# A change to a kernel

A Trainium2 kernel in Tile. Each change is traced through the code before it is run; then its result is given, and at the end why.

## The inputs

The reference program's inputs, by name, type and shape:

~~~text
L0_attn_x: float32 [4, 2048, 512]
L0_attn_input_weights: float32 [512, 512]
L0_attn_xis: float32 [512]
L0_attn_proj_matrix: float32 [512, 512]
L0_ffn_router_w: float32 [512, 64]
L0_ffn_gate_w: float32 [64, 512, 256]
L0_ffn_up_w: float32 [64, 512, 256]
L0_ffn_down_w: float32 [64, 256, 512]
L0_ffn_shared_gate_w: float32 [512, 256]
L0_ffn_shared_up_w: float32 [512, 256]
L0_ffn_shared_down_w: float32 [256, 512]
~~~

## The kernel

This version passes the check below.

~~~python
from contextlib import ExitStack
import concourse.bass as bass
import concourse.tile as tile
from concourse import mybir
from concourse.bass import ts
from concourse.masks import make_identity, make_upper_triangular
from concourse._compat import with_exitstack
FP = mybir.dt.float32
FPR = mybir.dt.float32r
I32 = mybir.dt.int32
AF = mybir.ActivationFunctionType
ALU = mybir.AluOpType
AX = mybir.AxisListType
PSUM = bass.MemoryType.PSUM
DRAM = bass.MemoryType.DRAM
P = 128
T = 8192
H = 512
R = 512
E = 64
I = 256
G = 8
EG = E // G
TG = 4
K = 8
CAP = 256
SCALE = 2.5
EPS = 1e-5
TB = 512
NB = T // TB
NS = TB // P
KC = H // P
RC = R // P
IC = I // P
NH = CAP // P
SLOTS4 = 40
UT = TB // 2
GAP = 5
NCH = T // P
TE = 4
TPAD = T + CAP
XW = H + E + 1
NEG = -1.0e30
TAKEN = -3.0e38
AFTER = mybir.DependencyInfo(mybir.DependencyClass.Sync, mybir.DependencyReason.DATA)
ORDER = mybir.DependencyInfo(mybir.DependencyClass.NoSync, mybir.DependencyReason.DATA)
@with_exitstack
def rfs_attention_moe_kernel(
    ctx: ExitStack,
    tc: tile.TileContext,
    x: bass.AP,
    iw: bass.AP,
    xis: bass.AP,
    proj: bass.AP,
    rw: bass.AP,
    gw: bass.AP,
    uw: bass.AP,
    dw: bass.AP,
    sgw: bass.AP,
    suw: bass.AP,
    sdw: bass.AP,
    out: bass.AP,
):
    nc = tc.nc
    xf = x.flatten_outer_dims()
    const = ctx.enter_context(tc.tile_pool(name="const", bufs=1))
    dram = ctx.enter_context(tc.tile_pool(name="dram", bufs=1, space=DRAM))
    ps_tr = ctx.enter_context(tc.tile_pool(name="ps_tr", bufs=2, space=PSUM))
    ps_mm = ctx.enter_context(tc.tile_pool(name="ps_mm", bufs=4, space=PSUM))
    ps_sm = ctx.enter_context(tc.tile_pool(name="ps_sm", bufs=2, space=PSUM))
    four = ctx.enter_context(tc.tile_pool(name="four", bufs=SLOTS4))
    rows = ctx.enter_context(tc.tile_pool(name="rows", bufs=4))
    rt = ctx.enter_context(tc.tile_pool(name="rt", bufs=1))
    act = ctx.enter_context(tc.tile_pool(name="act", bufs=4))
    def kib4(shape, name, dt=FPR):
        return four.tile(shape, dt, tag="four", name=name)
    xnw = dram.tile([TPAD, XW], FP, name="xnw")
    turned = dram.tile([NB // 2, 2, P, KC, TB], FP, name="turned")
    attn = dram.tile([NB // 2 * TB, H], FP, name="attn")
    upto = dram.tile([NCH * E, P], FP, name="upto")
    norms = dram.tile([NB + 1, TB], FP, name="norms")
    def upper(dst, src):
        return nc.scalar.copy(dst, src)
    def rest(dst, src, hi, on=nc.vector):
        return on.tensor_tensor(dst, src, hi.bitcast(FP), ALU.subtract)
    def products(ps, w, v, start, stop):
        n = len(w)
        for part, (a, b) in enumerate(((0, 0), (0, 1), (1, 0))):
            for c in range(n):
                last["pe"] = nc.tensor.matmul(
                    ps,
                    w[c][a],
                    v[c][b],
                    start=(start and part == 0 and c == 0),
                    stop=(stop and part == 2 and c == n - 1),
                )
        return last["pe"]
    def behind(a, b):
        tc.add_manual_dep(a.ins, b.ins.name, ORDER, reason="what a needs comes late")
    def in_turn(*group):
        for a in group:
            for b in last.get("pool", ()):
                behind(a, b)
        last["pool"] = group
    class Chunks:
        def __init__(self, n, name, dt=FPR, cols=TB):
            self.per = 1024 // cols
            self.t = [kib4([P, self.per, cols], name, dt) for _ in range(n // self.per)]
        def __getitem__(self, c):
            return self.t[c // self.per][:, c % self.per, :]
    def parts(pair, n, cols=slice(None)):
        hi, lo = pair
        return [(hi[c][:, cols], lo[c][:, cols]) for c in range(n)]
    def load_rows(src, name, at_once=2):
        xb = Chunks(NS, name, FP)
        for k, t in enumerate(xb.t):
            for s in range(0, 2, at_once):
                r0 = (2 * k + s) * P
                nc.sync.dma_start(
                    t[:, s : s + at_once, :],
                    src[r0 : r0 + at_once * P, :].rearrange("(s p) d -> p s d", p=P),
                )
        return xb
    def load_tokens(b):
        return load_rows(xf[ts(b, TB), :], "xb")
    def store_rows(b, k, xb):
        r0 = b * TB + k * UT
        return nc.sync.dma_start(
            out[r0 : r0 + UT, :].rearrange("(s p) d -> p s d", p=P), xb.t[k]
        )
    last = {}
    late_blocks = range(1, NB - 1, 2)
    last_stored = late_blocks[-1]
    wi = load_rows(iw, "wi", 1)
    ab = const.tile([P, RC], FP, name="ab")
    nc.sync.dma_start(ab, xis.rearrange("(c p) -> p c", p=P))
    pj = load_rows(proj, "pj")
    xbs = {0: load_tokens(0)}
    rw_sb = kib4([P, KC, E], "rw_sb", FP)
    nc.sync.dma_start(rw_sb, rw.rearrange("(c p) e -> p c e", p=P))
    def load_shared_gates():
        sgu = [kib4([P, KC, I], "sgu", FP) for _ in range(2)]
        for t, w in zip(sgu, (sgw, suw)):
            nc.sync.dma_start(t, w.rearrange("(c p) i -> p c i", p=P))
        return sgu
    def load_shared_down():
        sd = kib4([P, IC, H], "sd", FP)
        nc.sync.dma_start(sd, sdw.rearrange("(c p) h -> p c h", p=P))
        return sd
    xbs[1] = load_tokens(1)
    sgu = load_shared_gates()
    sd = load_shared_down()
    ident = const.tile([P, P], FP, name="ident")
    make_identity(nc, ident)
    ident_r = const.tile([P, P], FPR, name="ident_r")
    nc.gpsimd.tensor_copy(ident_r, ident)
    tri = kib4([P, P], "tri", FP)
    make_upper_triangular(nc, tri, 1.0, diag=True)
    tri_r = const.tile([P, P], FPR, name="tri_r")
    nc.gpsimd.tensor_copy(tri_r, tri)
    ones_r = const.tile([P, P], FPR, name="ones_r")
    nc.gpsimd.memset(tri, 1.0)
    nc.gpsimd.tensor_copy(ones_r, tri)
    earlier = const.tile([P, G, G], FP, name="earlier")
    nc.vector.memset(earlier, 1.0)
    nc.gpsimd.affine_select(
        out=earlier,
        in_=earlier,
        pattern=[[1, G], [-1, G]],
        compare_op=ALU.is_gt,
        fill=0.0,
        base=0,
        channel_multiplier=0,
    )
    slot_i = rt.tile([P, NH], I32, tag="we", name="slot_i", bufs=4)
    nc.gpsimd.iota(slot_i, pattern=[[P, NH]], base=0, channel_multiplier=1)
    slot = const.tile([P, NH], FP, name="slot")
    nc.gpsimd.tensor_copy(slot, slot_i)
    erow_i = kib4([P, E], "erow_i", I32)
    nc.gpsimd.iota(erow_i, pattern=[[1, E]], base=-E, channel_multiplier=0)
    erow = const.tile([P, E], FP, name="erow")
    nc.gpsimd.tensor_copy(erow, erow_i)
    taken = const.tile([P, E], FP, name="taken")
    nc.vector.memset(taken, 0.0)
    begun = [const.tile([P, NS, E], FP, name=f"begun{h}") for h in range(NH)]
    for t in begun:
        nc.gpsimd.memset(t, 0.0)
    zrow = rows.tile([P, XW], FP, tag="xw", name="zrow")
    nc.gpsimd.memset(zrow, 0.0)
    nc.gpsimd.memset(zrow[:, XW - 1 :], 1.0)
    for n in range(NH):
        nc.sync.dma_start(xnw[T + n * P : T + n * P + P, :], zrow)
    for n in range(NH):
        nc.sync.dma_start(out[T + n * P : T + n * P + P, :], zrow[:, :H])
    def inverse_root(y, v, on):
        a = rt.tile([P, NS], FP, tag="a", name="a", bufs=2)
        yi = y.bitcast(I32)
        nc.vector.tensor_scalar(yi, v.bitcast(I32), 1, None, ALU.logical_shift_right)
        last["seed"] = nc.vector.tensor_scalar(
            yi, yi, -1.0, float(0x5F3759DF), ALU.mult, ALU.add
        )
        for _ in range(3):
            on.tensor_tensor(a, y, v, ALU.mult)
            on.tensor_tensor(a, a, y, ALU.mult)
            on.tensor_scalar(a, a, -0.5, 1.5, ALU.mult, ALU.add)
            on.tensor_tensor(y, a, y, ALU.mult)
    SQ = 32
    padded = [const.tile([P, SQ], FP, name=f"padded{n}") for n in range(3)]
    for t in padded:
        nc.gpsimd.memset(t, 0.0)
    def as_row(n, cols):
        sq = rt.tile([P, SQ], FP, tag="sq", name="sq32", bufs=2)
        behind(nc.vector.transpose(sq, cols), last["rest"])
        row = norms[n].rearrange("(s k i) -> k s i", s=NS, i=SQ)
        for k in range(P // SQ):
            nc.sync.dma_start(row[k], sq[k * SQ : k * SQ + NS, :])
    def across(n):
        q = rt.tile([P, TB], FP, tag="q", name="q", bufs=3)
        nc.sync.dma_start(q, norms[n].partition_broadcast(P))
        return q
    def statistics(rows_of, after=NS * [None]):
        mv = rt.tile([P, NS, 2], FP, tag="mv", name="mv", bufs=2)
        for s in range(NS):
            st = rt.tile([P, 6], FP, tag="st", name="st", bufs=4)
            last["stats"] = nc.vector.bn_stats(st, rows_of[s])
            if after[s] is not None:
                behind(last["stats"], after[s])
            nc.vector.bn_aggr(mv[:, s, :], st)
        return mv
    def roots(b, mv, on=nc.gpsimd):
        ve = rt.tile([P, NS], FP, tag="ve", name="ve", bufs=2)
        nc.vector.tensor_scalar(ve, mv[:, :, 1], EPS, None, ALU.add)
        rstd = rt.tile([P, NS], FP, tag="rstd", name="rstd", bufs=2)
        inverse_root(rstd, ve, on)
        shift = rt.tile([P, NS], FP, tag="shift", name="shift", bufs=2)
        on.tensor_tensor(shift, mv[:, :, 0], rstd, ALU.mult)
        last["shift"] = on.tensor_scalar(shift, shift, -1.0, None, ALU.mult)
        q1 = rt.tile([P, NS], FP, tag="q1", name="q1", bufs=2)
        nc.gpsimd.tensor_tensor(q1, mv[:, :, 1], rstd, ALU.mult)
        nc.gpsimd.tensor_tensor(q1, q1, rstd, ALU.mult)
        nc.gpsimd.tensor_scalar(padded[b % 2][:, :NS], q1, -0.5 * H, None, ALU.mult)
        return rstd, shift
    def normalize(b, rstd, shift):
        xb = xbs[b]
        xw = [rows.tile([P, NH, XW], FP, tag="xw", name="xw") for _ in range(NS // NH)]
        for s in range(NS):
            normed_s = nc.scalar.activation(
                xw[s // NH][:, s % NH, :H],
                xb[s],
                AF.Identity,
                bias=shift[:, s : s + 1],
                scale=rstd[:, s : s + 1],
            )
            behind(normed_s, last["upper"])
        if b % 2:
            for k in range(TB // UT):
                store_rows(b, k, xb)
            del xbs[b]
        return xw
    def turn(src, name, pools=((ps_tr, "tr"),), after=None):
        hi = Chunks(KC, name + "_h")
        lo = Chunks(KC, name + "_l")
        for kc in range(KC):
            pool, tag = pools[kc % len(pools)]
            ps = pool.tile([P, TB], FP, tag=tag, name="ps_x")
            for s in range(NS):
                last["turn"] = nc.tensor.transpose(ps[:, ts(s, P)], src(s)[:, ts(kc, P)], ident)
                if after is not None:
                    behind(last["turn"], after)
                    after = None
            last["upper"] = upper(hi[kc], ps)
            last["rest"] = rest(lo[kc], ps, hi[kc])
        return hi, lo
    xTs = {}
    def look_up(b):
        xw = normed.pop(b)
        xT = turn(
            lambda s: xw[s // NH][:, s % NH, :],
            "xT",
            ((ps_tr, "tr"), (ps_sm, "sm")) if b else ((ps_mm, "mm"),),
            last["pe"],
        )
        if b % 2:
            for n, part in enumerate(xT):
                for k, t in enumerate(part.t):
                    nc.sync.dma_start(turned[b // 2, n, :, 2 * k : 2 * k + 2, :], t.bitcast(FP))
        yield
        pl = ps_sm.tile([P, TB], FP, tag="sm", name="ps_l")
        for n, v in enumerate(xT):
            for kc in range(KC):
                logits = nc.tensor.matmul(
                    pl,
                    rwp[:, kc].rearrange("p t e -> p (t e)"),
                    v[kc],
                    start=(n == 0 and kc == 0),
                    stop=(n == 1 and kc == KC - 1),
                )
                if n == 0 and kc == 0:
                    behind(logits, last["pe"])
        lt = act.tile([P, TB], FP, tag="t", name="lt")
        nc.scalar.copy(lt, pl)
        as_row(b, padded[b % 2])
        if b % 2 == 0:
            xTs[b] = xT
        yield
        pt = ps_sm.tile([P, NS, 2, E], FP, tag="sm", name="ps_lt")
        for s in range(NS):
            back = nc.tensor.transpose(
                pt[:, s].rearrange("p t e -> p (t e)"), lt[:, ts(s, P)], ident
            )
            if s == 0:
                behind(back, last["pe"])
        four_t = kib4([P, 4, NS, E], "lt4", FP)
        lg, lr, gt_t, eq_t = (four_t[:, k] for k in range(4))
        nc.scalar.copy(lr, pt[:, :, 1, :])
        nc.vector.tensor_tensor(lg, pt[:, :, 0, :], lr, ALU.add)
        for k, t in enumerate(xw):
            nc.scalar.activation(
                t[:, :, H : H + E], lg[:, k * NH : k * NH + NH, :], AF.Exp, scale=-1.0
            )
        yield
        gm = rt.tile([P, NS, G], FP, tag="gm", name="gm")
        nc.vector.tensor_reduce(
            gm, lg.rearrange("p s (g e) -> p s g e", e=EG), AX.X, ALU.max
        )
        other = gm.unsqueeze(2).to_broadcast([P, NS, G, G])
        own = gm.unsqueeze(3).to_broadcast([P, NS, G, G])
        gt, eq = (t.rearrange("p s (g h) -> p s g h", h=G) for t in (gt_t, eq_t))
        nc.vector.tensor_tensor(gt, other, own, ALU.is_gt)
        nc.vector.tensor_tensor(eq, other, own, ALU.is_equal)
        nc.vector.tensor_tensor(
            eq, eq, earlier.unsqueeze(1).to_broadcast([P, NS, G, G]), ALU.mult
        )
        nc.vector.tensor_tensor(gt, gt, eq, ALU.add)
        rank = rt.tile([P, NS, G], FP, tag="rank", name="rank")
        nc.vector.tensor_reduce(rank, gt, AX.X, ALU.add)
        pen = rt.tile([P, NS, G], FP, tag="pen", name="pen")
        nc.vector.tensor_scalar(pen, rank, float(TG), NEG, ALU.is_ge, ALU.mult)
        ml = lr
        nc.vector.tensor_tensor(
            ml.rearrange("p s (g e) -> p s g e", e=EG),
            lg.rearrange("p s (g e) -> p s g e", e=EG),
            pen.unsqueeze(3).to_broadcast([P, NS, G, EG]),
            ALU.add,
        )
        yield
        mr = gt_t
        top = rt.tile([P, NS, K], FP, tag="top", name="top", bufs=2)
        for s in range(NS):
            nc.vector.max(top[:, s, :], ml[:, s, :])
            nc.vector.match_replace(mr[:, s, :], top[:, s, :], ml[:, s, :], TAKEN)
        mask_r = rt.tile([P, NS, E], FPR, tag="mask", name="mask_r")
        nc.vector.tensor_scalar(mask_r, mr, TAKEN * 0.9, None, ALU.is_le)
        mask = mask_r.bitcast(FP)
        prior_r = rt.tile([P, NS, E], FPR, tag="prior", name="prior_r")
        prior = prior_r.bitcast(FP)
        nc.vector.tensor_copy(prior_r[:, 0, :], taken)
        for s in range(1, NS):
            nc.vector.tensor_tensor(
                prior_r[:, s, :], prior[:, s - 1, :], mask[:, s - 1, :], ALU.add
            )
        nc.vector.tensor_tensor(taken, prior[:, NS - 1, :], mask[:, NS - 1, :], ALU.add)
        yield
        yield
        pb = ps_sm.tile([P, NS, E], FP, tag="sm", name="ps_b")
        counted = nc.tensor.matmul(
            pb.rearrange("p s e -> p (s e)"),
            ones_r,
            prior_r.rearrange("p s e -> p (s e)"),
            start=True,
            stop=True,
        )
        behind(counted, last["pe"])
        pu = ps_sm.tile([P, NS // 2, P], FP, tag="sm", name="ps_u")
        for q in range(NS // 2):
            for part, (w, v) in enumerate(((mask_r, tri_r), (prior_r, ones_r))):
                nc.tensor.matmul(
                    pu[:, q, :],
                    w[:, 2 * q : 2 * q + 2, :].rearrange("p s e -> p (s e)"),
                    v,
                    start=part == 0,
                    stop=part == 1,
                )
        cu = rt.tile([P, NS // 2, P], FP, tag="cu", name="cu")
        nc.scalar.copy(cu, pu)
        nc.sync.dma_start(upto[ts(b, NS * E), :].rearrange("(q p) t -> p q t", p=P), cu)
        nc.scalar.activation(top, top, AF.Exp, scale=-1.0)
        nc.vector.tensor_scalar(top, top, 1.0, None, ALU.add)
        nc.vector.reciprocal(top, top)
        den = rt.tile([P, NS], FP, tag="den", name="den")
        nc.vector.tensor_reduce(den, top, AX.X, ALU.add)
        for k, t in enumerate(xw):
            nc.vector.tensor_scalar(
                t[:, :, H + E], den[:, k * NH : k * NH + NH], 1e-9, 1.0 / SCALE, ALU.max, ALU.mult
            )
            nc.sync.dma_start(
                xnw[b * TB + k * NH * P : b * TB + (k + 1) * NH * P, :].rearrange(
                    "(s p) d -> p s d", p=P
                ),
                t,
            )
        yield
        for h in range(NH):
            nc.vector.scalar_tensor_tensor(
                begun[h], pb, slot[:, h : h + 1], begun[h], ALU.is_le, ALU.add
            )
    def projected(v, rc, ps):
        products(ps, parts(pT, KC, ts(rc, P)), v, True, True)
    def exponent(dst, nsq, rc, ps):
        return nc.vector.scalar_tensor_tensor(
            dst, nsq, ab[:, rc : rc + 1], ps, ALU.mult, ALU.add
        )
    def gated(dst, g, u):
        nc.scalar.activation(dst, g, AF.Tanh, scale=0.5)
        nc.vector.scalar_tensor_tensor(dst, dst, 1.0, g, ALU.add, ALU.mult)
        nc.vector.scalar_tensor_tensor(dst, dst, 0.5, u, ALU.mult, ALU.mult)
    def feature(fT, v, nsq, rc, ps):
        f = act.tile([P, TB], FP, tag="t", name="f")
        projected(v, rc, ps)
        exponent(f, nsq, rc, ps)
        nc.scalar.activation(f, f, AF.Exp, scale=ab[:, rc : rc + 1])
        upper(fT[0][rc], f)
        last["dve"] = rest(fT[1][rc], f, fT[0][rc])
    def attended(po, fT, s, start):
        return products(po, parts(fT, RC, ts(s, P)), parts(fW, RC), start, True)
    def dense(b, xT, whole, w, rows_of):
        (sgu_h, sgu_l), (sd_h, sd_l) = w
        nsq = across(b) if whole else None
        hT = [kib4([P, IC, TB], "hT") for _ in range(2)]
        v = parts(xT, KC)
        for ic in range(IC):
            gu = []
            for n in range(2):
                ps = ps_mm.tile([P, TB], FP, tag="mm", name="ps_gu")
                wn = [(sgu_h[n][:, c, ts(ic, P)], sgu_l[n][:, c, ts(ic, P)]) for c in range(KC)]
                products(ps, wn, v, True, True)
                gu.append(ps)
            g, u = gu
            r = act.tile([P, TB], FP, tag="t", name="r")
            gated(r, g, u)
            upper(hT[0][:, ic, :], r)
            last["dve"] = rest(hT[1][:, ic, :], r, hT[0][:, ic, :])
            yield
        sds = [(sd_h[:, c, :], sd_l[:, c, :]) for c in range(IC)]
        xb, y = rows_of()
        done = []
        def shared(s, stop):
            po = ps_mm.tile([P, H], FP, tag="mm", name="ps_o")
            wn = [(hT[0][:, c, ts(s, P)], hT[1][:, c, ts(s, P)]) for c in range(IC)]
            products(po, wn, sds, True, stop)
            return po
        def finish(s, po):
            if y is not None:
                nc.vector.tensor_tensor(xb[s], xb[s], y[s], ALU.add)
            last["dve"] = nc.vector.tensor_tensor(xb[s], po, xb[s], ALU.add)
            done.append(s)
            if b == last_stored:
                r0 = b * TB + s * P
                nc.sync.dma_start(out[r0 : r0 + P, :], xb[s])
            elif s ^ 1 in done:
                store_rows(b, s // 2, xb)
        if whole:
            fT = Chunks(RC, "fT"), Chunks(RC, "fT")
            for rc in range(RC):
                ps = ps_mm.tile([P, TB], FP, tag="mm", name="ps_f")
                feature(fT, v, nsq, rc, ps)
                yield
        for s in range(NS):
            po = shared(s, not whole)
            if whole:
                attended(po, fT, s, False)
            finish(s, po)
            yield
    def fetch_block(b):
        xT = Chunks(KC, "xT_h"), Chunks(KC, "xT_l")
        for n, part in enumerate(xT):
            for k, t in enumerate(part.t):
                nc.sync.dma_start(t.bitcast(FP), turned[b // 2, n, :, 2 * k : 2 * k + 2, :])
        return xT
    def late_attention(blocks):
        blocks = list(blocks)
        nxt = fetch_block(blocks[0]), across(blocks[0])
        yield
        for n, b in enumerate(blocks):
            xu, nsq = nxt
            fT = Chunks(RC, "fU"), Chunks(RC, "fU")
            for rc in range(RC):
                ps = ps_sm.tile([P, TB], FP, tag="sm", name="ps_fu")
                feature(fT, parts(xu, KC), nsq, rc, ps)
                yield
            if n + 1 < len(blocks):
                nxt = fetch_block(blocks[n + 1]), across(blocks[n + 1])
            for s in range(NS):
                if s % 2 == 0:
                    yb = kib4([P, 2, H], "yb", FP)
                po = ps_sm.tile([P, H], FP, tag="sm", name="ps_y")
                attended(po, fT, s, True)
                last["dve"] = nc.vector.tensor_copy(yb[:, s % 2, :], po)
                if "down" in last:
                    behind(last["dve"], last["down"])
                if s % 2:
                    r0 = (b // 2) * TB + (s // 2) * UT
                    nc.sync.dma_start(
                        attn[r0 : r0 + UT, :].rearrange("(s p) d -> p s d", p=P), yb
                    )
                yield
    added = []
    def chain(group):
        for n, a in enumerate(group):
            for b in group[:n]:
                tc.declare_no_dep(a.ins, b.ins, reason="different rows")
            for b in added[-1] if added else ():
                tc.add_manual_dep(a.ins, b.ins.name, AFTER, reason="rows in common")
        added.append(group)
    wmv = statistics(wi)
    wT = turn(lambda s: wi[s], "wT", ((ps_tr, "tr"), (ps_sm, "sm")))
    wq = const.tile([P, NS], FP, name="wq")
    nc.gpsimd.tensor_tensor(wq, wmv[:, :, 0], wmv[:, :, 0], ALU.mult)
    nc.gpsimd.tensor_tensor(wq, wq, wmv[:, :, 1], ALU.add)
    nc.gpsimd.tensor_scalar(padded[2][:, :NS], wq, -0.5 * H, None, ALU.mult)
    as_row(NB, padded[2])
    wn = across(NB)
    pT = turn(lambda s: pj[s], "pT", ((ps_mm, "mm"),))
    rwp = const.tile([P, KC, 2, E], FPR, name="rwp")
    behind(upper(rwp[:, :, 0, :], rw_sb), last["upper"])
    rest(rwp[:, :, 1, :], rw_sb, rwp[:, :, 0, :], nc.gpsimd)
    normed = {}
    normed[0] = normalize(0, *roots(0, statistics(xbs[0], NS * [last["rest"]]), nc.vector))
    first = last["shift"]
    roots1 = roots(1, statistics(xbs[1], NS * [first]))
    seed1 = last["seed"]
    def split(t, name, after=(None, None)):
        hi, lo = kib4(list(t.shape), name + "_h"), kib4(list(t.shape), name + "_l")
        for a, b in zip((upper(hi, t), rest(lo, t, hi)), after):
            if b is not None:
                behind(a, b)
        return hi, lo
    def split_gates(gu):
        return list(zip(*(split(t, "gu") for t in gu)))
    def split_down(d):
        return split(d, "d")
    sgate = split(sgu[0], "gu", (None, seed1))
    ps_w = []
    for rc in range(RC):
        pool, tag = ((ps_sm, "sm"), (ps_tr, "tr"))[rc // 2]
        ps_w.append(pool.tile([P, H], FP, tag=tag, name="ps_f"))
        projected(parts(wT, KC), rc, ps_w[rc])
    late = look_up(0)
    next(late)
    upper0 = last["upper"]
    sup = split(sgu[1], "gu", (upper0, last["rest"]))
    fw = Chunks(RC, "fw", FP)
    for rc in range(RC):
        exponents = exponent(fw[rc], wn, rc, ps_w[rc])
        behind(exponents, last["rest"])
    normed[1] = normalize(1, *roots1)
    shared_w = list(zip(sgate, sup)), split(sd, "d", (upper0, exponents))
    eab = const.tile([P, RC], FP, name="eab")
    nc.scalar.activation(eab, ab, AF.Exp)
    coef = const.tile([P, RC], FP, name="coef")
    nc.vector.scalar_tensor_tensor(coef, eab, 1.0 / R, eab, ALU.mult, ALU.mult)
    next(late)
    next(late)
    fW = Chunks(RC, "fW_h"), Chunks(RC, "fW_l")
    def features_w(rc):
        f = fw[rc]
        behind(nc.scalar.activation(f, f, AF.Exp, scale=ab[:, rc : rc + 1]), upper0)
        behind(nc.vector.tensor_scalar(f, f, coef[:, rc : rc + 1], None, ALU.mult), first)
        upper(fW[0][rc], f)
        rest(fW[1][rc], f, fW[0][rc])
    line = const.tile([P, E, NH], I32, name="line")
    first_of = const.tile([P, E, NH], FP, name="first_of")
    who = const.tile([P, E, NH], I32, name="who")
    def chunks():
        for h in range(NH):
            j = rt.tile([P, E], FP, tag="j", name="j")
            nc.vector.tensor_reduce(j, begun[h].rearrange("p s e -> p e s"), AX.X, ALU.add)
            nc.vector.scalar_tensor_tensor(line[:, :, h], j, float(E), erow, ALU.mult, ALU.add)
            nc.vector.tensor_scalar(first_of[:, :, h], j, float(P), -float(P), ALU.mult, ALU.add)
    def find(at, e):
        for h in range(NH):
            in_turn(
                nc.gpsimd.indirect_dma_start(
                    out=at[:, e % TE, h, :],
                    out_offset=None,
                    in_=upto,
                    in_offset=bass.IndirectOffsetOnAxis(ap=line[:, e, h : h + 1], axis=0),
                )
            )
    def tokens_of(n, at, after):
        sl = slot.unsqueeze(1).to_broadcast([P, TE, NH])
        less = nc.vector.tensor_tensor(
            at, at, sl.unsqueeze(3).to_broadcast([P, TE, NH, P]), ALU.is_le
        )
        behind(less, after)
        tok = rt.tile([P, TE, NH], FP, tag="tok", name="tok", bufs=2)
        nc.vector.tensor_reduce(tok, at, AX.X, ALU.add)
        nc.vector.tensor_tensor(tok, tok, first_of[:, ts(n, TE), :], ALU.add)
        own = rt.tile([P, TE, NH], FP, tag="sown", name="sown", bufs=2)
        nc.vector.scalar_tensor_tensor(own, tok, float(T), sl, ALU.is_ge, ALU.mult)
        nc.vector.tensor_tensor(who[:, ts(n, TE), :], tok, own, ALU.add)
    def seek():
        chunks()
        ats = {}
        for e in range(E + TE):
            n, k = divmod(e, TE)
            if e < E:
                if k == 0:
                    ats[n] = kib4([P, TE, NH, P], "at", FP)
                find(ats[n], e)
            if k == 1 and n:
                tokens_of(n - 1, ats.pop(n - 1), last["dve"])
            yield
    def load_gates(e):
        gu = [kib4([P, KC, I], "gu", FP) for _ in range(2)]
        for t, w in zip(gu, (gw, uw)):
            nc.sync.dma_start(t, w[e].rearrange("(c p) i -> p c i", p=P))
        return gu
    def load_down(e):
        d = kib4([P, IC, H], "d", FP)
        nc.sync.dma_start(d, dw[e].rearrange("(c p) h -> p c h", p=P))
        return d
    def gather(e):
        xgs[e] = rows.tile([P, NH, XW], FP, tag="xw", name="xg")
        for h in range(NH):
            in_turn(
                nc.gpsimd.indirect_dma_start(
                    out=xgs[e][:, h, :],
                    out_offset=None,
                    in_=xnw,
                    in_offset=bass.IndirectOffsetOnAxis(ap=who[:, e, h : h + 1], axis=0),
                )
            )
    def turn_slots(e):
        xg = xgs.pop(e)
        xr = xg.bitcast(FPR)
        gp = [kib4([P, KC, CAP], "gT") for _ in range(2)]
        for c2 in range(KC // 2):
            pr = ps_tr.tile([P, 2, CAP], FPR, tag="tr", name="ps_t")
            ps = pr.bitcast(FP)
            for c in range(2):
                for h in range(NH):
                    turned_s = nc.tensor.transpose(
                        pr[:, c, ts(h, P)], xr[:, h, ts(c2 * 2 + c, P)], ident_r
                    )
                    if e == 0:
                        behind(turned_s, last["pe"])
            cs = slice(2 * c2, 2 * c2 + 2)
            upper(gp[0][:, cs, :], ps)
            turned_r = rest(gp[1][:, cs, :], ps, gp[0][:, cs, :])
        we = rt.tile([P, NH], FP, tag="we", name="we", bufs=4)
        shares = nc.vector.scalar_tensor_tensor(
            we, xg[:, :, H + e], 1.0, xg[:, :, H + E], ALU.add, ALU.mult
        )
        behind(shares, turned_r)
        nc.vector.reciprocal(we, we)
        wes[e] = we
        return gp
    def hidden(e, gp, w):
        hi, lo = w
        v = [(gp[0][:, c, :], gp[1][:, c, :]) for c in range(KC)]
        gu = []
        for n in range(2):
            ps = ps_mm.tile([P, IC, CAP], FP, tag="mm", name="ps_gu")
            for ic in range(IC):
                wn = [(hi[n][:, c, ts(ic, P)], lo[n][:, c, ts(ic, P)]) for c in range(KC)]
                products(ps[:, ic, :], wn, v, True, True)
            gu.append(ps)
        g, u = gu
        sg = act.tile([P, IC, CAP], FP, tag="t", name="sg")
        gated(sg, g, u)
        hp = kib4([P, 2, IC, CAP], "ehT")
        upper(hp[:, 0], sg)
        last["dve"] = rest(hp[:, 1], sg, hp[:, 0])
        return hp
    def down(e, hp, w):
        dh, dl = w
        group = []
        ye = yes[e % len(yes)]
        for h in range(NH):
            po = ps_mm.tile([P, H], FP, tag="mm", name="ps_e")
            products(
                po,
                [(hp[:, 0, c, ts(h, P)], hp[:, 1, c, ts(h, P)]) for c in range(IC)],
                [(dh[:, c, :], dl[:, c, :]) for c in range(IC)],
                True,
                True,
            )
            nc.scalar.activation(ye[:, h, :], po, AF.Copy, scale=wes[e][:, h : h + 1])
            now = nc.gpsimd.indirect_dma_start(
                out=out,
                out_offset=bass.IndirectOffsetOnAxis(ap=who[:, e, h : h + 1], axis=0),
                in_=ye[:, h, :],
                in_offset=None,
                compute_op=ALU.add,
            )
            group.append(now)
        chain(group)
        in_turn(*group)
    xgs, wes, gps, gates, downs, gws, dws, hps = ({} for _ in range(8))
    slots = seek()
    rest_of = late_attention(late_blocks)
    rest_steps = len(late_blocks) * (RC + NS)
    fronts = {0: late}
    xbs[2] = load_tokens(2)
    step = 0
    def routing(t):
        for b in sorted(fronts):
            if next(fronts[b], fronts) is fronts:
                del fronts[b]
        b, k = divmod(t + GAP, GAP)
        if k == (b == 1) and b < NB:
            fronts[b] = look_up(b)
            next(fronts[b])
        if k == GAP - 3 and b + 1 < NB:
            normed[b + 1] = normalize(b + 1, *roots(b + 1, statistics(xbs[b + 1])))
        if k == 1 and b + 2 < NB:
            xbs[b + 2] = load_tokens(b + 2)
    for b in range(0, NB, 2):
        for n, _ in enumerate(dense(b, xTs.pop(b), True, shared_w, lambda: (xbs.pop(b), None))):
            if b == 0 and n < RC:
                features_w(n)
            routing(step)
            step += 1
            if b == NB - 2:
                if n in (0, 2):
                    gates[n // 2] = load_gates(n // 2)
                if n == 4:
                    downs[0] = load_down(0)
                if n == 3:
                    next(rest_of)
                if n == 8:
                    for k in range(RC):
                        for _ in range(2):
                            next(slots)
                        next(rest_of)
                    for e in range(4):
                        gather(e)
    for n in range(NS):
        next(rest_of)
        if n < 2:
            next(slots)
        if n == 0:
            gws[0] = split_gates(gates.pop(0))
    rest_steps -= RC + NS
    gps[0] = turn_slots(0)
    yes = [kib4([P, NH, H], "ye", FP) for _ in range(3)]
    def ends():
        order = [NB - 1, *late_blocks]
        def one(b, w, xT, y, early):
            def fetch():
                return load_rows(out[ts(b, TB), :], "xo"), y
            got = fetch() if early else None
            whole = b not in late_blocks
            return dense(b, xT, whole, w, lambda: got or fetch()), 2 + whole * RC + NS
        raw, w = (load_shared_gates(), load_shared_down()), []
        cur, left = one(order[0], w, fetch_block(order[0]), None, False)
        yield
        w += [split_gates(raw[0]), split_down(raw[1])]
        yield
        ahead = 0
        for n in range(len(order)):
            nxt = None
            if n + 1 < len(order):
                b = order[n + 1]
                fetched = fetch_block(b), load_rows(attn[ts(b // 2, TB), :], "y")
            for k in range(ahead, left):
                next(cur)
                if k == 2 and n + 1 < len(order):
                    nxt, steps = one(b, w, *fetched, True)
                if nxt is not None and k in (left - 4, left - 2):
                    next(nxt)
                yield
            next(cur, None)
            if nxt is not None:
                cur, left, ahead = nxt, steps, 2
    last_of = ends()
    for i in range(E + 1):
        if i + 2 < E:
            gates[i + 2] = load_gates(i + 2)
        if i + 1 < E:
            downs[i + 1] = load_down(i + 1)
        if i < E:
            hps[i] = hidden(i, gps.pop(i), gws.pop(i))
        next(slots, None)
        if i + 4 < E:
            gather(i + 4)
        if i + 1 < E:
            gps[i + 1] = turn_slots(i + 1)
            gws[i + 1] = split_gates(gates.pop(i + 1))
        for _ in range(rest_steps * i // E, rest_steps * (i + 1) // E):
            next(rest_of, None)
        if i >= E - 2:
            next(last_of)
        if i == E:
            next(last_of)
        if i > 0:
            down(i - 1, hps.pop(i - 1), dws.pop(i - 1))
        if i < E:
            dws[i] = split_down(downs.pop(i))
            if i == E - 2:
                last["down"] = last["rest"]
    for _ in last_of:
        pass
_INS = [
    "L0_attn_x",
    "L0_attn_input_weights",
    "L0_attn_xis",
    "L0_attn_proj_matrix",
    "L0_ffn_router_w",
    "L0_ffn_gate_w",
    "L0_ffn_up_w",
    "L0_ffn_down_w",
    "L0_ffn_shared_gate_w",
    "L0_ffn_shared_up_w",
    "L0_ffn_shared_down_w",
]
def kernel(**inputs):
    import numpy as _np
    import concourse.bacc as _bacc
    import concourse.tile as _tile
    from concourse import mybir as _mybir
    from concourse.bass_utils import run_bass_kernel_spmd as _run
    nc = _bacc.Bacc("TRN2", target_bir_lowering=False, num_devices=1)
    arrays, args = {}, []
    for name in _INS:
        a = _np.ascontiguousarray(inputs[name])
        arrays[f"in_{name}_dram"] = a
        args.append(
            nc.dram_tensor(f"in_{name}_dram", a.shape, _mybir.dt.from_np(a.dtype), kind="ExternalInput").ap()
        )
    args.append(nc.dram_tensor("out_0_dram", (TPAD, H), FP, kind="ExternalOutput").ap())
    with _tile.TileContext(nc) as tc:
        rfs_attention_moe_kernel(tc, *args)
    r = _run(nc, [arrays], core_ids=[0])
    return r.results[0]["out_0_dram"][:T].reshape(inputs["L0_attn_x"].shape)
~~~

## The check

Each version is built for the chip and then run in the instruction-level simulator with its race detector on. The run must end, and the outputs must be finite and agree with the reference within bounds. A version can fail by a data race, a semaphore race, a deadlock, NaN or inf, wrong values, a read of memory that it has not written, or a refusal by the build. The simulator fills memory that was never written with NaN and refuses most reads of bytes that still belong to an earlier tile. Tile gives a tile its slot at its first write; tiles of one tag take their slots in the order in which the code first writes them, while other ready work may be reordered; a deadlock over slots is found when the kernel is built. The race detector takes semaphore waits and drains, with what follows from them, as order. Queue order serves between TensorE's matmuls and transposes, except in the row-tile case below; on another engine it does not order a compute instruction's write after an earlier compute instruction's read, whatever the distance. It also counts as data races, when nothing orders them, two engines on one PSUM bank and 32-partition quadrant, reads included; two matmuls from different row tiles of one tiling mode into one bank and quadrant; and two Pool instructions in which different Q7 cores both read or both write the same 16 partitions, the cores being counted from each operand's start partition. A wait on an engine's compute instruction covers its earlier compute instructions. Most reads of SBUF or PSUM bytes last written under another tensor's name are refused, padding included.

## Change 1, to the kernel above

~~~diff
--- before.py
+++ after.py
@@ -451,7 +451,7 @@
             return po
         def finish(s, po):
             if y is not None:
-                nc.vector.tensor_tensor(xb[s], xb[s], y[s], ALU.add)
+                behind(nc.vector.tensor_tensor(xb[s], xb[s], y[s], ALU.add), last["dve"])
             last["dve"] = nc.vector.tensor_tensor(xb[s], po, xb[s], ALU.add)
             done.append(s)
             if b == last_stored:
@@ -531,7 +531,8 @@
     seed1 = last["seed"]
     def split(t, name, after=(None, None)):
         hi, lo = kib4(list(t.shape), name + "_h"), kib4(list(t.shape), name + "_l")
-        for a, b in zip((upper(hi, t), rest(lo, t, hi)), after):
+        last["split"] = rest(lo, t, hi)
+        for a, b in zip((upper(hi, t), last["split"]), after):
             if b is not None:
                 behind(a, b)
         return hi, lo
@@ -764,11 +765,12 @@
             if n + 1 < len(order):
                 b = order[n + 1]
                 fetched = fetch_block(b), load_rows(attn[ts(b // 2, TB), :], "y")
+            whole = n == 0
             for k in range(ahead, left):
                 next(cur)
                 if k == 2 and n + 1 < len(order):
                     nxt, steps = one(b, w, *fetched, True)
-                if nxt is not None and k in (left - 4, left - 2):
+                if nxt is not None and k in (left - 4 - whole, left - 2):
                     next(nxt)
                 yield
             next(cur, None)
@@ -799,7 +801,7 @@
         if i < E:
             dws[i] = split_down(downs.pop(i))
             if i == E - 2:
-                last["down"] = last["rest"]
+                last["down"] = last["split"]
     for _ in last_of:
         pass
 _INS = [
~~~

### Trace

1. The diff in order.
 - `finish`: the VectorE add `xb[s] + y[s]` gains an ORDER edge from `last["dve"]`. It touches xb and y (SBUF), and no new bytes.
 - `split`: `last["split"] = rest(lo, t, hi)` now stands on a line before the `zip` that calls `upper(hi, t)`. It touches hi and lo, tag "four", 40 slots.
 - `ends`: a local `whole = n == 0` moves one early `next(nxt)` from `left - 4` to `left - 5` in the first trip.
 - Main loop: at i == 62, `last["down"]` takes `last["split"]` in place of `last["rest"]`.

2. `finish`. Is `last["dve"]` set before its first use, and can the edge point forwards? `feature` and `dense` both assign it during the block loop, and `y is not None` occurs only for late blocks in `ends`, long after. The named instruction is always traced earlier, is on VectorE, and the new add comes later on VectorE. A backward edge on one engine cannot close a cycle of data dependencies, which point back in trace order too. The edge is NoSync, so it carries no semaphore; the data dependency on y and xb is still tracked by Tile. This place closes.

3. `ends`, first trip. order[0] is 15, which is not in range(1, 15, 2), so left = 2 + 4 + 4 = 10. Trips k = 0, 1 do the two ic steps, 2 to 5 the features, 6 to 9 the s steps. Before: `next(nxt)` at 6 and 8; now at 5 and 8. `nxt` is made at k == 2, so it exists at 5. At k = 5 `next(cur)` has finished feature rc = 3, and fT's four tiles (two chunks each) were first written by rc = 2, at k = 4. So the hT pair of `nxt` is first written after them. The number of advances stays two, so `ahead = 2` stays right. For n = 1, left = 6 and `whole` is False: k in (2, 4), as before. `one` assigns its own local `whole`, so no name collides.

4. Main loop, i = 62. `dws[62] = split_down(...)` ran on the line above, so `last["split"]` names the VectorE subtract for that down weight. The later `behind(last["dve"], last["down"])` in `late_attention` is traced after it, also on VectorE. Again the edge runs backwards in trace order, provided that subtract itself can be issued.

5. `split`, first call: `sgate = split(sgu[0], "gu", (None, seed1))`. The line `hi, lo = kib4(...), kib4(...)` makes two fresh tiles of [128, 4, 256], 4 KiB per partition; neither has a slot, since a slot comes at the first write. Next comes `rest(lo, t, hi)`, which is `on.tensor_tensor(dst, src, hi.bitcast(FP), ALU.subtract)`: it writes lo and reads t and hi. Who has written hi? Only `upper(hi, t)`, `nc.scalar.copy(dst, src)`, does so, and it now sits in `zip((upper(hi, t), last["split"]), after)`, evaluated afterwards.

6. Does evaluation order rescue it? Before, the tuple `(upper(hi, t), rest(lo, t, hi))` evaluated left to right, so the copy was traced first. Now the subtract is traced first. Tile derives dependencies from trace order: the copy becomes a write after the subtract's read of hi, not its producer. Could the added edges reverse it? `after` gives `behind(rest, seed1)` only; nothing puts the subtract behind the copy, and the tracked order forbids it.

7. What does the subtract find at hi? hi is a tile with no write before it. Any bytes it is given are either never written (NaN) or belong to an earlier tile of tag "four", such as one from wi. The check refuses either read. The same fault repeats for `sup`, the split of sd, and every expert's `split_gates` and `split_down`, 3 calls per expert. It does not depend on scheduling.

8. Could another stop come sooner? No data race is needed here, as the subtract and copy are ordered by the tracked read-then-write. The printed lines do not show whether the builder itself objects to a read of a tile with no slot; that would be the alternative form. NaN reaching the output would come only after the unwritten read.

9. Weighing: hunks 1, 3 and 4 hold up. The swapped order in `split` is certain on every schedule and met in the prologue, before any block is processed. Forecast: the version fails on the subtract's read of `hi` before the copy has written it.

Verdict before the run: it reads memory that it has not written, or goes out of bounds (chance of passing: 2 in 100).

### Result

The version read memory that it had not written, or went out of bounds.

~~~text
RuntimeError: Attempt to read data for sbuf tensor gu_h_335 (id: 75) accessed memory that's uninitialized
~~~

## Trying a fix

Steps 5 to 7 found this fault: `gu_h_335` is a `hi` tile made under the name "gu_h" in `split`, read uninitialized by `rest`. A repair must trace `upper(hi, t)` before `last["split"] = rest(lo, t, hi)`; `split` is the only place with the swapped order.

~~~diff
--- before.py
+++ after.py
@@ -532,6 +532,7 @@
     def split(t, name, after=(None, None)):
         hi, lo = kib4(list(t.shape), name + "_h"), kib4(list(t.shape), name + "_l")
+        top = upper(hi, t)
         last["split"] = rest(lo, t, hi)
-        for a, b in zip((upper(hi, t), last["split"]), after):
+        for a, b in zip((top, last["split"]), after):
             if b is not None:
                 behind(a, b)
~~~

The copy is again traced before the subtract, so Tile makes the subtract wait for the written `hi`, in every call of `split`. No tile is added. The first fault may have hidden one in the other hunks: the earlier `next(nxt)` at k = 5 in tag "four", or the new ORDER edges. Those edges point back in trace order, and the early step follows the last feature, so a pass is likely. Chance of passing: 91 in 100.

The patched version passed the check.

The run confirms that tracing the copy first removes the read of unwritten memory, and that the other hunks pass together with it; the patched version was not run on a chip. None of those hunks was tested alone, so none is proven by itself. The patch cures the fault: the subtract again reads what the copy wrote. It gives up no part of the change, and no other place needs mending.

## Why change 1 failed

The deciding rule is in the check: memory must be written before it is read. Tile takes dependencies from the order in which the code issues instructions. Before the change, left-to-right evaluation of the tuple `(upper(hi, t), rest(lo, t, hi))` protected these lines.

A chip would be harmed too (not run): by the code, `lo` would be `t` minus leftover bytes, while `hi` is filled correctly afterwards. Every product using `lo` would then be wrong.

The trace in hindsight. The trace's forecast was right. Steps 5 and 6 decided it.

Step 9 is false in "before any block is processed": `normalize(0, ...)` and the statistics of blocks 0 and 1 are traced before `sgate`. The split does come before `look_up(0)`.

The numbers in step 3 hold on a recount: left = 10, advances at 5 and 8, then 2 and 4 with left = 6. So do 4 KiB per tile and three calls per expert.

Step 7's "such as one from wi" was a guess about slots. The result settles it for this read as uninitialized memory. It also settles step 8's doubt: the reported stop is the data read, not a tile without a slot. The patched version passed, so no second fault was hidden behind the first under this check.

To carry over. When an edit moves a helper call, for instance out of a tuple to keep its handle, check that it still comes after the calls that write what it is meant to read, since Tile follows the order in which the code issues instructions.
